# A change to a kernel

A Trainium2 kernel in raw Bass. Each change is traced through the code before it is run; then its result is given, and at the end why.

## The inputs

From the reference program:

~~~python
kernel_name = 'mk_adj_preln_d4_adj_256_8a90e8'
~~~

The reference program's inputs, by name, type and shape:

~~~text
x: float32 [2708, 256]
adj: float32 [2708, 2708]
L0_gnn_W: float32 [256, 256]
L0_gnn_a: float32 [512, 1]
L0_gnn_w_ih: float32 [768, 256]
L0_gnn_w_hh: float32 [768, 256]
L0_gnn_b_ih: float32 [768]
L0_gnn_b_hh: float32 [768]
L1_gnn_W: float32 [256, 256]
L2_gnn_W1: float32 [64, 256]
L2_gnn_W2: float32 [64, 64]
L2_gnn_W3: float32 [64, 256]
L2_gnn_U1: float32 [2, 256, 256]
L2_gnn_U2: float32 [2, 256, 256]
L2_gnn_ln_g: float32 [256]
L2_gnn_ln_b: float32 [256]
L3_gnn_W1: float32 [256, 32]
L3_gnn_W2: float32 [32, 256, 256]
L3_gnn_b: float32 [32, 256]
~~~

## The kernel

This version passes the check below. Parts that the changes do not touch are left out, as marked.

~~~python
import math
import concourse.bass as bass
from concourse import mybir
from contextlib import ExitStack
F32 = mybir.dt.float32
F16 = mybir.dt.float16
BF16 = mybir.dt.bfloat16
F8 = mybir.dt.float8e4
I32 = mybir.dt.int32
ALU = mybir.AluOpType
ACT = mybir.ActivationFunctionType
AX = mybir.AxisListType
N, D = 2708, 256
T = -(-N // 128)
NP = T * 128
DA = 64
K3 = 32
BANK = 512
# ... lines 19 to 21 left out
LCH = [(c, min(BANK, N - c)) for c in range(0, N, BANK)]
NL = len(LCH)
SH = 1024.0
LOADS = 4
# ... lines 26 to 40 left out
W3C = K3 * D // BANK
# ... lines 42 to 45 left out
def pipelined(eng, stages, count=T):
    deepest = max(lag for lag, _ in stages)
    first = deepest + deepest % 2 + 2
    pairs = (count - first) // 2
    def step(s):
        for lag, f in stages:
            if 0 <= s - lag < count:
                f(s - lag, (s - lag) % 2)
    for s in range(first):
        step(s)
    with eng.Fori(0, pairs, 1) as i:
        for u in range(2):
            for lag, f in stages:
                f(i * 2 + (first + u - lag), (first + u - lag) % 2)
    for s in range(first + 2 * pairs, count + deepest):
        step(s)
def unrolled(eng, stages, count=T):
    deepest = max(lag for lag, _ in stages)
    for s in range(count + deepest):
        for lag, f in stages:
            if 0 <= s - lag < count:
                f(s - lag, (s - lag) % 2)
# ... lines 68 to 81 left out
    def after(self, k=None):
        self.eng.wait_ge(self.sem, k or self.n)
def reuse(eng, sem, t, per=1, buffers=2):
    if not (isinstance(t, int) and t < buffers):
# ... lines 86 to 88 left out
def reuse_moved(eng, sem, t, k):
    if not (isinstance(t, int) and t < 2):
# ... lines 91 to 119 left out
def constants(core, x):
    nc = core.nc
    with nc.cleanup_on_exit(), ExitStack() as ctx:
# ... lines 123 to 125 left out
        def _(sp):
            for n in range(LOADS):
                part = slice(T * n // LOADS, T * (n + 1) // LOADS)
                sp.dma_start(core.X[:].rearrange("p (t f) -> p t f", t=T)[:, part, :],
                             x.rearrange("(t p) f -> p t f", p=128)[:, part, :]).then_inc(core.x_loaded[n], 16)
# ... lines 131 to 148 left out
def layernorm(core, name, src, relu=True, parts=False, scale_rows=None, affine=None, x_kept=None, weights=None,
              counted=0, loading=False):
    nc, X, H, HL = core.nc, core.X, core.H, core.HL
    with nc.cleanup_on_exit(), ExitStack() as ctx:
# ... lines 153 to 166 left out
        if affine is not None:
            @block.sync
            def _(sp):
                sp.dma_start(gain[:], affine.partition_broadcast(128)).then_inc(sem["affine_loaded"], 16)
                for n in range(LOADS):
                    part = slice(T * n // LOADS, T * (n + 1) // LOADS)
                    sp.dma_start(X[:].rearrange("p (t f) -> p t f", t=T)[:, part, :],
                                 x_kept.rearrange("(t p) f -> p t f", p=128)[:, part, :]).then_inc(kept_loaded[n], 16)
                if weights:
                    parts_in, split, weights_loaded = weights
                    for n in range(4):
                        blk = slice(n * KF, n * KF + KF)
                        sp.dma_start(parts_in[:, blk], split[:, blk]).then_inc(weights_loaded, 16)
        @block.vector
        def _(dve):
# ... lines 182 to 206 left out
            def low(t, k):
# ... lines 208 to 225 left out
            if parts:
                unrolled(dve, [(0, high), (1, low)])
# ... lines 228 to 237 left out
        def _(act):
# ... lines 239 to 241 left out
            def rows(t, k):
                act.activation(cols(H, t), cols(src, t), ACT.Relu if relu else ACT.Identity,
                               bias=cols(nmr, t, 1), scale=cols(rstd, t, 1)).then_inc(sem["rows_done"], 1)
# ... lines 245 to 250 left out
            unrolled(act, [(0, rows), (1, high)] if parts else [(0, rows)])
def load_weight(sp, sem, dst, dram, rows=128):
    sp.dma_start(dst[:].rearrange("p (c n) -> p c n", n=dram.shape[1]),
                 dram.rearrange("(c p) n -> p c n", p=rows)).then_inc(sem, 16)
# ... lines 255 to 266 left out
def attention_features(core, V, S, dB, dpB, dmin, W, a):
    nc, HL, idh = core.nc, core.HL, core.idh
    xt_bank, wh_bank = core.bank[0:2], core.bank[2:4]
    with nc.cleanup_on_exit(), ExitStack() as ctx:
# ... lines 271 to 286 left out
        def _(pe):
# ... lines 288 to 295 left out
            pipelined(pe, [(0, transposes), (1, product)])
            pe.wait_ge(rep_ready, 1)
            for n, (b, m) in enumerate(CHUNKS):
# ... lines 299 to 305 left out
        def _(act):
            def evacuate(t, k):
                reuse(act, wh_ready, t)
                act.wait_ge(xt_ready, t + 1)
                act.activation(xT[k][:], xt_bank[k][:, 0:D], ACT.Copy, scale=1 / SH).then_inc(xT_ready, 1)
            def rows(t, k):
                act.wait_ge(wh_ready, t + 1)
                act.activation(cols(V, t), wh_bank[k][:, 0:D], ACT.Copy).then_inc(rows_done, 1)
            pipelined(act, [(0, evacuate), (1, rows)])
            for n, (b, m) in enumerate(CHUNKS):
# ... lines 316 to 319 left out
        def _(dve):
            dve.wait_ge(loaded, 32)
            def rest(t, k):
# ... lines 323 to 330 left out
                dve.tensor_copy(S[:, bass.ds(t, 1)], sd[:, 2 * k:2 * k + 1]).then_inc(scored, 1)
                dve.tensor_copy(dcol[:, bass.ds(t, 1)], sd[:, 2 * k + 1:2 * k + 2]).then_inc(scored, 1)
            pipelined(dve, [(0, rest)])
# ... lines 334 to 341 left out
def adjacency_times(pe, ps, a8, V, start=True):
    for j in range(T):
        for part in range(2):
            last = pe.matmul(ps, a8[:, j * 128:j * 128 + 128],
                             V[:, (2 * j + part) * D:(2 * j + part) * D + D],
                             start=start and j == 0 and part == 0, stop=j == T - 1 and part == 1)
    return last
def gat_gru(core, V, S, dpB, dmin, adj, adjT8, w_ih, w_hh, b_ih, b_hh):
# ... lines 350 to 352 left out
    with nc.cleanup_on_exit(), ExitStack() as ctx:
# ... lines 354 to 367 left out
        weight_parts = [[sb(f"{n}{part}", [128, 6 * D], F16) for part in "HL"] for n in ("wih", "whh")]
        bi, bh = sb("bi", [128, 3 * D]), sb("bh", [128, 3 * D])
        A = [sb(f"A{k}", [128, NP]) for k in range(2)]
        P = [sb(f"P{k}", [128, NP]) for k in range(2)]
# ... lines 372 to 378 left out
        xH, xL = ([sb(f"x{part}{k}", [128, 2 * D], F16) for k in range(2)] for part in "HL")
# ... lines 380 to 386 left out
        def _(sp):
# ... lines 388 to 398 left out
            pipelined(sp, [(0, load), (1, store)])
# ... lines 400 to 402 left out
        def _(pool):
# ... lines 404 to 408 left out
            pipelined(pool, [(0, rows_copied)])
        @block.vector
        def _(dve):
# ... lines 412 to 414 left out
            for i, (whole, (high, low)) in enumerate(zip(weights, weight_parts)):
                dve.wait_ge(w_high, i + 1)
                dve.scalar_tensor_tensor(out=low[:], in0=whole, scalar=SG, in1=high[:], op0=ALU.mult,
                                         op1=ALU.subtract).then_inc(w_low, 1)
            dve.wait_ge(w_low, 2)
            def mask(t, k):
# ... lines 421 to 424 left out
                c(dve.tensor_copy(sk(k, 0), S[:, bass.ds(t, 1)]))
# ... lines 426 to 482 left out
            def statistics(t, k):
                dve.wait_ge(updated, t + 1)
                dve.bn_stats(cols(core.stats, t, 6), cols(X, t)).then_inc(counted, 1)
            pipelined(dve, [(3, take_product), (0, mask), (1, row_scale), (7, statistics), (6, update), (4, gates),
                            (5, candidate), (0, larger), (3, low_features), (0, probabilities)])
        @block.scalar
        def _(act):
# ... lines 490 to 492 left out
            def gentle(t, k):
                reuse(act, merged, t, buffers=1)
                act.wait_ge(small, t * 7 + 7)
                act.activation(E2[:], P[k][:, 0:N], ACT.Exp, bias=sk(k, 6), scale=SLOPE).then_inc(exp_done, 1)
            def steep(t, k):
                act.wait_ge(exp_done, t * 2 + 1)
                act.activation(P[k][:, 0:N], P[k][:, 0:N], ACT.Exp, bias=sk(k, 5)).then_inc(exp_done, 1)
# ... lines 500 to 527 left out
            pipelined(act, [*copies[0], *copies[1], (0, gentle), *copies[2], (0, steep), (3, features), *copies[3],
                            (4, sigmoids), *copies[4], (5, tanh), *copies[5]])
        @block.tensor
        def _(pe):
            pe.wait_ge(padded, 2)
            pe.wait_ge(loaded, 64)
            def transposes(t, k, n):
# ... lines 535 to 537 left out
                if not (isinstance(t, int) and t * NCH + n < 2):
# ... lines 539 to 543 left out
            def adjacency(t, k, n):
# ... lines 545 to 549 left out
                if not (isinstance(t, int) and t * NCH + n < 1):
# ... lines 551 to 574 left out
            def features(t, k):
# ... lines 576 to 578 left out
                for j, a in enumerate((hp[k], hp[k], hc[k], hc[k])):
# ... lines 580 to 582 left out
            def gates(t, k):
# ... lines 584 to 586 left out
                def times_parts(ps, sources, n, off):
                    pairs = [(x[k][:, i * D:i * D + D], weight_parts[i][part]) for i in sources
                             for x, part in ((xH, 0), (xL, 0), (xH, 1))]
                    for m, (x, w) in enumerate(pairs):
# ... lines 591 to 597 left out
            pipelined(pe, [*rounds[0], *rounds[1], (3, features), *rounds[2], *rounds[3], *rounds[4], *rounds[5],
# ... lines 599 to 614 left out
def gcn(core, adjT8, W, W2, split):
    nc, X, HL = core.nc, core.X, core.HL
    y_bank, t_bank, o_bank = core.bank[0:2], core.bank[2:4], core.bank[4:6]
    with nc.cleanup_on_exit(), ExitStack() as ctx:
# ... lines 619 to 653 left out
        def _(pe):
# ... lines 655 to 671 left out
            pipelined(pe, [(0, product), (1, transposes), (2, weight)])
        @block.scalar
        def _(act):
            def evacuate(t, k):
                reuse(act, o_ready, t)
                act.wait_ge(yt_ready, t + 1)
                act.activation(yT[k][:], t_bank[k][:, 0:D], ACT.Copy, scale=1 / SH).then_inc(yT_ready, 1)
# ... lines 679 to 684 left out
            unrolled(act, [(1, evacuate), (1, high)])
        @block.vector
        def _(dve):
# ... lines 688 to 695 left out
            def low(n, _):
# ... lines 697 to 701 left out
            def statistics(t, k):
                dve.wait_ge(added, t + 1)
                dve.bn_stats(cols(core.stats, t, 6), cols(X, t)).then_inc(counted, 1)
            unrolled(dve, [(0, scale), (2, add), (3, statistics), (2, low)])
def keys(core, name, src, kH, kL, qHL, shape, W1, W2, W3, x_kept=None, pending=None, shift=None):
# ... lines 707 to 711 left out
    MOMENT = 2 * DA + 1
# ... lines 713 to 715 left out
    with nc.cleanup_on_exit(), ExitStack() as ctx:
# ... lines 717 to 757 left out
        def _(pool):
# ... lines 759 to 765 left out
            if x_kept is not None:
# ... lines 767 to 769 left out
                pipelined(pool, [(0, shift_rows)])
        @block.tensor
        def _(pe):
# ... lines 773 to 831 left out
            for n, (b, m) in enumerate(BATCHES):
# ... lines 833 to 839 left out
        def _(act):
            def evacuate(n):
                k, (b, m) = n % 2, CHUNKS[n]
                for c in range(2):
                    if n >= 2:
                        act.wait_ge(k_ready, n - 1)
                    act.wait_ge(xt_ready, n * 2 + c + 1)
                    act.activation(xT[k][:, c * BANK:c * BANK + m * 128], t_bank[c][:, 0:m * 128], ACT.Copy,
                                   scale=1.0 if plain else 1 / SH).then_inc(xT_ready, 1)
# ... lines 849 to 854 left out
            def rows(n):
# ... lines 856 to 876 left out
            for n in range(NCH + 1):
                if n < NCH:
                    evacuate(n)
                if n > 0:
                    query_high(n - 1)
                if n < NCH:
                    first_product(n)
                    rows(n)
# ... lines 885 to 887 left out
            for n, (b, m) in enumerate(BATCHES):
# ... lines 889 to 895 left out
        def _(dve):
# ... lines 897 to 905 left out
            def keep_query(n):
# ... lines 907 to 909 left out
                part = qHL[DA:, b * 128:b * 128 + w]
                dve.scalar_tensor_tensor(out=part, in0=q_bank[DA:, 0:w], scalar=SQ, in1=part,
# ... lines 912 to 922 left out
            for n, (b, m) in enumerate(BATCHES):
                dve.wait_ge(rows_copied, n + 1)
                part = lambda o, w: s_bank[n % 4][:, 0:m * MOMENT].rearrange("p (t n) -> p t n", n=MOMENT)[:, :, o:o + w]
                q = scr[:, b * DA:(b + m) * DA].rearrange("p (t n) -> p t n", n=DA)
                dve.tensor_copy(mean[:, b:b + m].unsqueeze(2), part(2 * DA, 1))
                dve.tensor_tensor(q, q, part(DA, DA), ALU.mult).then_inc(second_done, 1)
# ... lines 929 to 942 left out
def diffusion_step(core, name, srcA, srcF, dstA, dstF, kH, kL, qHL, shape, adjT8, U1, U2, pending, evals, aim, bins,
# ... lines 944 to 947 left out
    with nc.cleanup_on_exit(), ExitStack() as ctx:
# ... lines 949 to 965 left out
        in_order = pipelined if spare is None else unrolled
        M = [core.X[:, j * NP:(j + 1) * NP] for j in range(2)]
        low, junk = sb("low", [128, N + 1]), sb("junk", [128, N // 2], BF16)
# ... lines 969 to 974 left out
        under, signs = sb("under", [128, 4]), sb("signs", [128, 4])
        top8 = sb("top8", [128, 4 * 8])
        first = [sb(f"first{q}", [128, 4]) for q in range(2)]
        second = [sb(f"second{q}", [128, 4]) for q in range(2)]
        found = [first, second][evals - 1]
# ... lines 980 to 989 left out
        rank, listed, rows = sb("rank", [128, 16]), sb("listed", [128, 16]), sb("rows", [128, 1])
# ... lines 991 to 1001 left out
        def _(sp):
# ... lines 1003 to 1014 left out
            if pending is None:
                in_order(sp, [(1, load)], T // 2)
            else:
                in_order(sp, [(1, load), (3, lambda p, q: store(p, q, 1)), (2, lambda p, q: store(p, q, 0))], T // 2)
# ... lines 1019 to 1021 left out
        def _(pool):
# ... lines 1023 to 1028 left out
            pool.memset(rows[:], 0.0).then_inc(padded, 1)
            pool.wait_ge(padded, 21)
            pool.memset(rows[0:N - (T - 1) * 128, :], 1.0).then_inc(padded, 1)
# ... lines 1032 to 1058 left out
            def excess(c, p, q, j, S):
                t, y = S[q][:, j:j + 1], S[q][:, 2 + j:3 + j]
                c(pool.tensor_scalar(y, at(signs, q, j), 0.5, N / 2, ALU.mult, ALU.add))
                c(pool.tensor_scalar(y, y, t, at(under, q, j), ALU.mult, ALU.subtract))
                c(pool.tensor_tensor(y, y, rows_of(p, q, j)[:, N:N + 1], ALU.add))
                return t, y
            def newton(p, q, j, dst, goal, done):
                pool.wait_ge(summed, (p * 2 + j) * 2 * evals + 2)
                c = begin_steps()
                t, y = excess(c, p, q, j, first)
# ... lines 1069 to 1078 left out
            def secant(p, q, j, dst, goal, done):
                pool.wait_ge(summed, (p * 2 + j) * 2 * evals + 4)
                c = begin_steps()
                t, y = excess(c, p, q, j, second)
                c(pool.tensor_tensor(pa[:], second[q][:, j:4:2], first[q][:, j:4:2], ALU.subtract))
# ... lines 1084 to 1097 left out
            if evals == 1:
                newton_0, newton_1 = ((0, lambda p, q, j=j: newton(p, q, j, final, aim, ready)) for j in range(2))
                in_order(pool, [guess_0, newton_0, guess_1, newton_1], T // 2)
            else:
# ... lines 1102 to 1104 left out
                in_order(pool, [guess_0, secant_1, newton_0, guess_1, secant_0, newton_1], T // 2)
        @block.tensor
        def _(pe):
# ... lines 1108 to 1110 left out
            def transposes(p, j, n):
# ... lines 1112 to 1115 left out
                if not (isinstance(t, int) and t * NCH + n < nb):
# ... lines 1117 to 1121 left out
            def logits(p, q, j, n):
                t = p * 2 + j
                c, m = LCH[n]
                if not (isinstance(t, int) and t * NL + n < 2):
                    pe.wait_ge(l_done, t * NL + n - 1)
                for part, k in enumerate((kH, kL)):
                    last = pe.matmul(l_bank[n % 2][:, 0:m], cols(qHL, t, 128), k[:, c:c + m],
                                     start=part == 0, stop=part == 1)
                last.then_inc(l_ready, 1)
            def neighbours(p, j, n):
                t = p * 2 + j
                ps = pvf_bank[j][:, D:]
                if n == 0:
                    moved(pe, a8_loaded, t, j)
                    reuse(pe, u_added, t)
                    core.fence(pe)
                    for part, ap in enumerate((hi, lo)):
                        pe.matmul(ps, core.idh[:], ap(srcF, t), start=part == 0, stop=False)
                for i in range(T * n // 3, T * (n + 1) // 3):
                    for part, ap in enumerate((hi, lo)):
                        pe.matmul(ps, a8[j][:, i * 128:i * 128 + 128], ap(srcF, i), start=False,
                                  stop=i == T - 1 and part == 1)
            def attend(p, j, n):
                t = p * 2 + j
                pe.wait_ge(pT_done, t * NCH + (NCH // 2 if n == 0 else NCH))
                for i in range(T * n // 2, T * (n + 1) // 2):
                    last = pe.matmul(pvf_bank[j][:, 0:D], PT[:, i * 128:i * 128 + 128], srcA[:, i * D:i * D + D],
                                     start=i == 0, stop=i == T - 1)
                if n == 1:
                    last.then_inc(pv_ready, 1)
            def turn(p, j):
                t = p * 2 + j
                reuse(pe, vT_ready, t, buffers=1)
                pe.wait_ge(taken, t * 2 + 2)
                for i, a in enumerate((va, va, vf, vf)):
                    last = pe.transpose(xt_bank[:, i * 128:i * 128 + 128],
                                        a[:, i % 2 * 128:i % 2 * 128 + 128], core.idf[:])
                last.then_inc(vt_ready, 1)
            def mix(p, j):
                t = p * 2 + j
                pe.wait_ge(vT_ready, t + 1)
                times_weight(pe, pvf_bank[j][:, 0:D], vT[:, 0:D], u2, stop=False)
                times_weight(pe, pvf_bank[j][:, 0:D], vT[:, D:], u1, start=False).then_inc(u_ready, 1)
            def all_transposes(p, j):
                for n in range(NCH):
                    transposes(p, j, n)
            def half(j, mixed):
                rows = [(2, lambda p, q, n=n: neighbours(p, j, n)) for n in range(3)]
                chunks = [(0, lambda p, q, n=n: logits(p, q, j, n)) for n in range(NL)]
                return [*chunks[0:2], rows[0], *chunks[2:4], rows[1], *chunks[4:], rows[2],
# ... lines 1172 to 1178 stand in the diff
            act.activation(u1[:], u1[:], ACT.Copy, scale=1 / SH).then_inc(scaled, 1)
            def turned(p, j, n):
                t = p * 2 + j
                b, m = CHUNKS[n]
                if n == 0:
                    reuse(act, pv_ready, t, buffers=1)
                act.wait_ge(pT_ready, t * NCH + n + 1)
                act.activation(PT[:, b * 128:(b + m) * 128], p_bank[n % len(p_bank)][:, 0:m * 128],
                               ACT.Copy).then_inc(pT_done, 1)
            def evacuate(p, q, j, n):
                t = p * 2 + j
                c, m = LCH[n]
                if n == 0 and j == 0:
                    reuse(act, p_ready, p, buffers=len(E))
                act.wait_ge(l_ready, t * NL + n + 1)
                act.activation(rows_of(p, q, j)[:, c:c + m], l_bank[n % 2][:, 0:m], ACT.Copy,
                               scale=1 / (SQ * SQ)).then_inc(l_done, 1)
            def exponentials(p, q, j):
                t = p * 2 + j
                e8 = top8[:, 16 * q + 8 * j:16 * q + 8 * j + 8]
                act.wait_ge(top8_done, t + 1)
                act.activation(at(nm, q, j), e8[:, 0:1], ACT.Copy, scale=-1.0).then_inc(neg_max, 1)
                act.wait_ge(neg_max, t + 1)
                act.activation(rows_of(p, q, j)[:, 0:N], rows_of(p, q, j)[:, 0:N], ACT.Exp, bias=at(nm, q, j),
                               accum_out=at(Z, q, j))
# ... lines 1204 to 1228 stand in the diff
                core.fence(act)
                sums(p, q, j, 1, second)
            def products(p, j):
                t = p * 2 + j
                act.wait_ge(taken, t * 2 + 2)
                if dstA is not None:
                    core.fence(act)
                    act.activation(cols(dstA, t), va[:], ACT.Copy).then_inc(v_hi, 1)
                    act.activation(hi(dstF, t), vf[:], ACT.Copy).then_inc(v_hi, 1)
                act.wait_ge(vt_ready, t + 1)
                act.activation(vT[:], xt_bank[:], ACT.Copy).then_inc(vT_ready, 1)
            def rows_turned(p, j):
                for n in range(NCH):
                    turned(p, j, n)
# ... lines 1243 to 1260 stand in the diff
                core.fence(dve)
                dve.sem_clear(sem)
                return Steps(dve, sem)
            def column(a, j):
                return a[:, j:j + 1]
            def pair(a):
                return a.rearrange("p (j e) -> p j e", j=2)
            def take(p, q, j):
                t = p * 2 + j
                reuse(dve, vt_ready, t, buffers=1)
                if dstA is not None:
                    reuse(dve, v_hi, t, 2, buffers=1)
                    reuse(dve, v_lo, t, buffers=1)
                dve.wait_ge(pv_ready, t + 1)
                core.fence(dve)
                dve.tensor_scalar(va[:], pvf_bank[j][:, 0:D], at(recips, q, j), None,
                                  ALU.mult).then_inc(taken, 1)
                dve.tensor_scalar(vf[:], pvf_bank[j][:, D:], cols(core.rdeg1, t, 1), None,
                                  ALU.mult).then_inc(taken, 1)
            def finish(p, j):
                t = p * 2 + j
                if dstA is not None:
                    dve.wait_ge(taken, t * 2 + 2)
                    dve.wait_ge(v_hi, t * 2 + 2)
                    dve.tensor_tensor(lo(dstF, t), vf[:], hi(dstF, t), ALU.subtract).then_inc(v_lo, 1)
                dve.wait_ge(u_ready, t + 1)
                if pending is None:
                    dve.tensor_tensor(cols(H, t), cols(H, t), pvf_bank[j][:, 0:D], ALU.add).then_inc(u_added, 1)
                else:
                    if not (isinstance(p, int) and p == 0):
                        dve.wait_ge(z_stored[j], p * 16)
                    core.fence(dve)
                    dve.tensor_scalar(z[j][:], pvf_bank[j][:, 0:D], 1.0, None, ALU.mult).then_inc(u_added, 1)
            def largest(p, q, j):
                dve.wait_ge(l_done, (p * 2 + j) * NL + NL)
                core.fence(dve)
                dve.max(top8[:, 16 * q + 8 * j:16 * q + 8 * j + 8], rows_of(p, q, j)[:, 0:N]).then_inc(top8_done, 1)
            def lower(s, p, q, j):
                S = final[q]
                s(dve.scalar_tensor_tensor(out=low[:], in0=rows_of(p, q, j)[:, 0:N + 1], scalar=column(S, j),
                                           in1=rows_of(p, q, j)[:, 0:N + 1], op0=ALU.is_lt, op1=ALU.mult,
                                           accum_out=S[:, 2 + j:3 + j]))
            def candidates(p, q, j):
# ... lines 1304 to 1306 left out
                for b in range(bins):
                    s(dve.max(cand[j][:, 8 * b:8 * b + 8], low[:, edges[b]:edges[b + 1]]))
# ... lines 1309 to 1312 left out
            def picked(s, tiles):
                part = lambda j, r: best[:, j * depth + r:j * depth + r + 8]
                replaced = [s.n, s.n]
                for r in range(0, depth, 8):
                    found_8 = [None, None]
                    for j in tiles:
                        s.after(replaced[j])
                        found_8[j] = s(dve.max(part(j, r), cand[j][:]))
                    if r + 8 < depth:
                        for j in tiles:
                            s.after(found_8[j])
                            replaced[j] = s(dve.match_replace(cand[j][:], part(j, r), cand[j][:], -1.0))
                s.after()
            def threshold(q, out, tiles):
                s = steps(sorting)
                y, e8 = final[q][:, 2:4], top8[:, 16 * q:16 * q + 16]
                part = lambda a, j: a[:, j * depth:j * depth + depth]
# ... lines 1330 to 1335 left out
                for j in tiles:
                    blk = slice(8 * j, 8 * j + 8)
                    s(dve.tensor_tensor_scan(out=part(run, j), data0=part(best, j), data1=part(best, j), initial=0.0,
# ... lines 1339 to 1344 left out
                for j in tiles:
                    s(dve.scalar_tensor_tensor(out=part(sel, j), in0=part(run, j), scalar=column(y, j),
                                               in1=part(best, j), op0=ALU.is_ge, op1=ALU.mult))
# ... lines 1348 to 1354 left out
            def at_or_above(c, p, q, j, t, sums, op=ALU.is_ge):
                c(dve.scalar_tensor_tensor(out=M[j][:, 0:N + 1], in0=rows_of(p, q, j)[:, 0:N + 1], scalar=t,
                                           in1=rows_of(p, q, j)[:, 0:N + 1], op0=op, op1=ALU.mult,
                                           accum_out=sums[:, j:j + 1]))
            def keep(p, q, j):
                if not (isinstance(p, int) and p == 0):
# ... lines 1361 to 1413 left out
            def number_ties(c, p, q, j):
                c(dve.tensor_scalar(low[:, 0:N], rows_of(p, q, j)[:, 0:N], column(answer[q], j), None, ALU.is_equal))
                c(dve.tensor_tensor_scan(out=low[:, 0:N], data0=low[:, 0:N], data1=low[:, 0:N], initial=0.0,
                                         op0=ALU.add, op1=ALU.bypass))
                c(dve.tensor_tensor(column(above, j), low[:, N - 1:N], column(answer[q], j), ALU.mult))
                c(dve.tensor_tensor(column(above, j), column(kept, j), column(above, j), ALU.subtract))
            def split_ties(c, p, q, j):
# ... lines 1421 to 1425 left out
                c(dve.scalar_tensor_tensor(out=low[:, 0:N], in0=rows_of(p, q, j)[:, 0:N], scalar=column(answer[q], j),
                                           in1=low[:, 0:N], op0=ALU.is_equal, op1=ALU.mult))
                c(dve.scalar_tensor_tensor(out=M[j][:, 0:N], in0=low[:, 0:N], scalar=column(quota, j),
                                           in1=M[j][:, 0:N], op0=ALU.is_lt, op1=ALU.mult,
                                           accum_out=column(kept, j)))
            def again(p, q, valid):
                s = steps(extra)
                S, P = final[q], found[q]
                t, y = S[:, 0:2], S[:, 2:4]
                s(dve.tensor_tensor(diff[:], S[:], P[:], ALU.subtract))
# ... lines 1436 to 1440 left out
                s(dve.tensor_copy(P[:], S[:]))
# ... lines 1442 to 1471 left out
            def first_ties(p, q, j):
# ... lines 1473 to 1483 left out
                c(dve.match_replace(low[:, 0:N], listed[:, 0:8], rows_of(p, q, j)[:, 0:N], 2.0))
                c(dve.match_replace(low[:, 0:N], listed[:, 8:16], low[:, 0:N], 2.0))
                c(dve.scalar_tensor_tensor(out=M[j][:, 0:N], in0=low[:, 0:N], scalar=column(answer[q], j),
# ... lines 1487 to 1500 left out
            def settle(p, q):
                valid = rows if isinstance(p, int) and p == T // 2 - 1 else None
# ... lines 1503 to 1506 left out
                with dve.If(raised(0) > 0):
                    for j in range(2):
                        with dve.If(raised(2 + j) > 0):
                            first_ties(p, q, j)
                            with dve.If(raised(4 + j) > 0):
                                general(p, q, j)
                dve.sem_clear(search)
                c = Chain(dve, search)
                c(dve.scalar_tensor_tensor(out=need[:], in0=of(Z, q), scalar=1e-12, in1=kept[:],
                                           op0=ALU.mult, op1=ALU.max))
                dve.reciprocal(of(recips, q), need[:]).then_inc(p_ready, 1)
                dve.wait_ge(p_ready, p + 1)
            dve.wait_ge(padded, 22)
            dve.memset(flags[:], 0.0).then_inc(flag, 1)
            dve.wait_ge(flag, 1)
            take_1 = (3, lambda p, q: take(p, q, 1))
            finish_1 = (3, lambda p, q: finish(p, 1))
            take_0 = (2, lambda p, q: take(p, q, 0))
            finish_0 = (2, lambda p, q: finish(p, 0))
            largest_0, largest_1 = (0, lambda p, q: largest(p, q, 0)), (0, lambda p, q: largest(p, q, 1))
            below_0, below_1 = (1, lambda p, q: below(p, q, 0)), (1, lambda p, q: below(p, q, 1))
            sort = (1, lambda p, q: threshold(q, answer[q], (0, 1)))
            sort_0, sort_1 = ((1, lambda p, q, j=j: threshold(q, answer[q], (j,))) for j in range(2))
            keep_0, keep_1 = (1, lambda p, q: keep(p, q, 0)), (1, lambda p, q: keep(p, q, 1))
            check = (1, settle)
            def statistics(p, q):
                if p == T // 2 - 1:
                    for t in range(counted):
                        if t % 2 == 0:
                            dve.wait_ge(u_added, t + 1)
                        dve.bn_stats(cols(core.stats, t, 6), cols(H, t)).then_inc(h_counted, 1)
            if evals == 1:
# ... lines 1539 to 1546 stand in the diff
    wh, wl = parts_in[:, 0:2 * KF], parts_in[:, 2 * KF:4 * KF]
    with nc.cleanup_on_exit(), ExitStack() as ctx:
        sem = lambda n: nc.alloc_semaphore(f"fil_{n}")
        sb = lambda n, s, d=F32: core.sb(f"fil_{n}", s, d, ctx)
        loaded = sem("loaded")
        xt_ready, xT_ready, xT_lo, node_ready, node_done, nb_ready, nb_done = (
            sem(n) for n in ("xt_ready", "xT_ready", "xT_lo", "node_ready", "node_done", "nb_ready", "nb_done"))
        hw_ready, weighted, scaled, x_hi, x_lo = (
            sem(n) for n in ("hw_ready", "weighted", "scaled", "x_hi", "x_lo"))
        w1, bsb = sb("w1", [128, 2 * K3]), sb("b", [K3, D])
        xT = [sb(f"xT{k}", [128, D]) for k in range(2)]
        xTh = [sb(f"xTh{k}", [128, D], F16) for k in range(2)]
        xTl = [sb(f"xTl{k}", [128, D], F16) for k in range(2)]
        node = [sb(f"node{k}", [128, K3]) for k in range(2)]
        nodeT = [sb(f"nodeT{k}", [K3, 128]) for k in range(2)]
        acc = [sb(f"acc{k}", [128, D]) for k in range(2)]
        block = ctx.enter_context(nc.Block())
        @block.sync
        def _(sp):
            load_weight(sp, loaded, w1, W1)
            sp.dma_start(bsb[:], b).then_inc(loaded, 16)
            sp.wait_ge(loaded, 32)
        @block.vector
        def _(dve):
            def lows(t, k):
                reuse(dve, hw_ready, t, W3C)
                dve.wait_ge(xT_ready, t * 2 + 2)
                dve.tensor_tensor(xTl[k][:], xt_bank[k][:, 0:D], xTh[k][:], ALU.subtract).then_inc(xT_lo, 1)
            def weigh(t, k):
                dve.wait_ge(node_done, t * 2 + 2)
                reuse(dve, x_lo, t)
                c = Chain(dve, weighted, t * K3)
                for n in range(K3):
                    ps = w_bank[n // 2 % 4][:, n % 2 * D:n % 2 * D + D]
                    if n % 2 == 0:
                        dve.wait_ge(hw_ready, t * W3C + n // 2 + 1)
                    if n == 0:
                        c(dve.tensor_scalar(acc[k][:], ps, node[k][:, 0:1], None, ALU.mult))
                    else:
                        c(dve.scalar_tensor_tensor(out=acc[k][:], in0=ps, scalar=node[k][:, n:n + 1],
                                                   in1=acc[k][:], op0=ALU.mult, op1=ALU.add))
                dve.tensor_scalar(acc[k][:], acc[k][:], SX / (SH * SW), None, ALU.mult).then_inc(scaled, 1)
            def low(t, k):
                dve.wait_ge(x_hi, t + 1)
                dve.tensor_tensor(lo(X3, t), acc[k][:], hi(X3, t), ALU.subtract).then_inc(x_lo, 1)
# ... lines 1592 to 1598 stand in the diff
                reuse(act, hw_ready, t, W3C)
                act.wait_ge(xt_ready, t + 1)
                act.activation(xT[k][:], xt_bank[k][:, 0:D], ACT.Copy, scale=1 / SH).then_inc(xT_ready, 1)
                act.activation(xTh[k][:], xt_bank[k][:, 0:D], ACT.Copy).then_inc(xT_ready, 1)
            def nodes(t, k):
                reuse(act, scaled, t)
                act.wait_ge(node_ready, t + 1)
                act.activation(node[k][:], n_bank[k][:, 0:K3], ACT.Copy).then_inc(node_done, 1)
                act.activation(nodeT[k][:], n_bank[k][0:K3, 128:256], ACT.Copy).then_inc(node_done, 1)
            def high(t, k):
                act.wait_ge(scaled, t + 1)
                core.fence(act)
                act.activation(hi(X3, t), acc[k][:], ACT.Copy).then_inc(x_hi, 1)
            pipelined(act, [(0, features), (1, nodes), (2, high)])
        @block.tensor
        def _(pe):
            pe.wait_ge(loaded, 32)
            def transposes(t, k):
                reuse(pe, xT_lo, t)
                transpose_parts(pe, xt_bank[k], HL, t, core.idh).then_inc(xt_ready, 1)
            def nodes(t, k):
                reuse(pe, nb_done, t)
                pe.wait_ge(xT_ready, t * 2 + 2)
                times_weight(pe, n_bank[k][:, 0:K3], xT[k], w1, K3)
                for c in range(2):
                    last = pe.matmul(n_bank[k][0:K3, 128:256], w1[:, c * K3:c * K3 + K3],
                                     xT[k][:, c * 128:c * 128 + 128], start=c == 0, stop=c == 1)
                last.then_inc(node_ready, 1)
# ... lines 1627 to 1637 stand in the diff
                        x, blk = slice(c * 128, c * 128 + 128), slice(c * KF + n * BANK, c * KF + (n + 1) * BANK)
                        pe.matmul(w_bank[n % 4][:], xTh[k][:, x], wh[:, blk], start=c == 0, stop=False)
# ... lines 1640 to 1646 stand in the diff
        sem = lambda n: nc.alloc_semaphore(f"out_{n}")
        a8_loaded, stored = ([sem(f"{n}{k}") for k in range(2)] for n in ("a8_loaded", "stored"))
        ready, summed, finished = sem("ready"), sem("summed"), sem("finished")
        a8 = [core.sb(f"out_a8{k}", [128, NP], F8, ctx) for k in range(2)]
        y = [core.sb(f"out_y{k}", [128, D], F32, ctx) for k in range(2)]
        block = ctx.enter_context(nc.Block())
        @block.sync
        def _(sp):
            def load(t, k):
                reuse(sp, ready, t)
                sp.dma_start(a8[k][:].bitcast(F16), adjT8[bass.ds(t * 128, 128), :]).then_inc(a8_loaded[k], 16)
            def store(t, k):
                sp.wait_ge(finished, t + 1)
                sp.dma_start(out[bass.ds(t * 128, 128), :], y[k][:]).then_inc(stored[k], 16)
            pipelined(sp, [(0, load), (2, store)])
            for t in (T - 2, T - 1):
                moved(sp, stored, t, t % 2)
        @block.tensor
        def _(pe):
            def product(t, k):
                reuse(pe, summed, t)
                moved(pe, a8_loaded, t, k)
                core.fence(pe)
                adjacency_times(pe, core.bank[k][:, 0:D], a8[k], X3).then_inc(ready, 1)
            pipelined(pe, [(0, product)])
        @block.vector
        def _(dve):
            def add(t, k):
                reuse_moved(dve, stored, t, k)
                dve.wait_ge(ready, t + 1)
                dve.scalar_tensor_tensor(out=y[k][:], in0=core.bank[k][:, 0:D], scalar=1 / SX,
                                         in1=cols(H, t), op0=ALU.mult, op1=ALU.add).then_inc(summed, 1)
# ... lines 1679 to 1681 left out
            pipelined(dve, [(0, add)])
def build(nc, x, adj, L0_W, L0_a, L0_w_ih, L0_w_hh, L0_b_ih, L0_b_hh, L1_W, L2_W1, L2_W2, L2_W3, L2_U1, L2_U2,
          L2_g, L2_b, L3_W1, L3_W2, L3_b, out):
    with ExitStack() as whole:
# ... lines 1686 to 1690 left out
        with ExitStack() as ctx:
            V = core.sb("V", [128, T * D], F32, ctx)
            S, dmin, dpB = (core.sb(n, [128, m], F32, ctx) for n, m in (("S", T), ("dmin", 1), ("dpB", NP)))
            layernorm(core, "ln0", core.X, parts=True, loading=True)
            with ExitStack() as c:
                attention_features(core, V, S, core.sb("dB", [128, NP], F32, c), dpB, dmin, L0_W, L0_a)
            gat_gru(core, V, S, dpB, dmin, adj, adjT8, L0_w_ih, L0_w_hh, L0_b_ih, L0_b_hh)
        degrees(core)
        layernorm(core, "ln1", core.X, parts=True, scale_rows=core.dinv, counted=T)
        split = nc.dram_tensor("split", [128, 4 * KF], F16, kind="Internal").ap()
# ... lines 1701 to 1712 left out
        with ExitStack() as ctx:
            parts_in = core.sb("parts_in", [128, 4 * KF], F16, ctx)
            weights_loaded = ctx.enter_context(nc.semaphore("weights_loaded"))
            layernorm(core, "ln2b", core.H, relu=False, affine=L2_g, x_kept=x_kept,
                      weights=(parts_in, split, weights_loaded), counted=T - 3)
            layernorm(core, "ln3", core.X, parts=True, counted=T)
            X3 = core.sb("X3", [128, T * 2 * D], F16, ctx)
            filters(core, X3, L3_W1, parts_in, weights_loaded, L3_b)
            gather(core, X3, adjT8, out)
def kernel(**inputs):
# ... lines 1723 to 1727 left out
    rows = lambda a: np.ascontiguousarray(a)
# ... lines 1729 to 1751 left out
    for name, a in arrays.items():
        fed[f"in_{name}"] = rows(a)
# ... lines 1754 to 1757 left out
~~~

## The check

Each version is built for the chip and then run in the instruction-level simulator with its race detector on. The run must end, and the outputs must be finite and agree with the reference within bounds. A version can fail by a data race, a semaphore race, a deadlock, NaN or inf, wrong values, a read of memory that it has not written, or a refusal by the build. The simulator fills memory that was never written with NaN and refuses most reads of bytes that still belong to an earlier tile.

## Change 1, to the kernel above

~~~diff
--- before.py
+++ after.py
@@ -1172,7 +1172,17 @@
                         (2, lambda p, q: all_transposes(p, j)), (mixed, lambda p, q: turn(p, 1 - j)),
                         (2, lambda p, q: attend(p, j, 0)), (mixed, lambda p, q: mix(p, 1 - j)),
                         (2, lambda p, q: attend(p, j, 1))]
-            in_order(pe, [*half(0, 3), *half(1, 2)], T // 2)
+            def half_ahead(j):
+                following, lag = 1 - j, 1 - j
+                chunks = [(lag, lambda p, q, n=n: logits(p, q, following, n)) for n in range(NL)]
+                rows = [(3 - j, lambda p, q, n=n: neighbours(p, following, n)) for n in range(3)]
+                return [(3, lambda p, q: all_transposes(p, j)), (4 - j, lambda p, q: turn(p, following)),
+                        *chunks[0:2], (3, lambda p, q: attend(p, j, 0)), (4 - j, lambda p, q: mix(p, following)),
+                        *chunks[2:4], (3, lambda p, q: attend(p, j, 1)), *chunks[4:], *rows]
+            if evals == 1:
+                in_order(pe, [*half(0, 3), *half(1, 2)], T // 2)
+            else:
+                in_order(pe, [*half_ahead(0), *half_ahead(1)], T // 2)
         @block.scalar
         def _(act):
             act.wait_ge(loaded, 32)
@@ -1204,25 +1214,32 @@
                 act.activation(e8, e8, ACT.Exp, bias=at(nm, q, j))
                 act.wait_ge(mass_ready, t + 1)
                 act.activation(at(mass, q, j), at(mass, q, j), ACT.Exp, scale=-1.0).then_inc(exp_done, 1)
-            def sums(p, q, j, r, S):
+            def sums(p, q, j, r, S, which=(0, 1)):
                 t = p * 2 + j
-                for i, (func, a) in enumerate(((ACT.Relu, under), (ACT.Sign, signs))):
+                for i in which:
+                    func, a = ((ACT.Relu, under), (ACT.Sign, signs))[i]
                     n = 2 * r + i
                     if not (isinstance(t, int) and t == 0 and n == 0):
                         act.wait_ge(summed, t * 2 * evals + n)
                         core.fence(act)
                     act.activation(junk[:].bitcast(F8), rows_of(p, q, j)[:, 0:N], func, bias=S[q][:, j:j + 1], scale=-1.0,
                                    saturate=False, accum_out=at(a, q, j)).then_inc(summed, 1)
-            def first_sums(p, q, j):
+            def first_relu(p, q, j):
                 t = p * 2 + j
                 act.wait_ge(guessed, t * 2 + 1)
                 act.activation(first[q][:, j:j + 1], at(chance, q, j), ACT.Exp).then_inc(begun, 1)
                 act.wait_ge(begun, t * 2 + 1)
                 core.fence(act)
-                sums(p, q, j, 0, first)
+                sums(p, q, j, 0, first, (0,))
+            def first_sign(p, q, j):
+                t = p * 2 + j
+                sums(p, q, j, 0, first, (1,))
                 act.wait_ge(guessed, t * 2 + 2)
                 act.activation(at(bell, q, j), at(bell, q, j), ACT.Exp,
                                scale=0.5 / QUANTILE ** 2).then_inc(begun, 1)
+            def first_sums(p, q, j):
+                first_relu(p, q, j)
+                first_sign(p, q, j)
             def second_sums(p, q, j):
                 t = p * 2 + j
                 act.wait_ge(aimed, t + 1)
@@ -1243,18 +1260,23 @@
             def all_evacuated(p, q, j):
                 for n in range(NL):
                     evacuate(p, q, j, n)
-            products_0, products_1 = (2, lambda p, q: products(p, 0)), (3, lambda p, q: products(p, 1))
-            turned_0, turned_1 = ((2, lambda p, q, j=j: rows_turned(p, j)) for j in range(2))
-            logits_0, logits_1 = ((0, lambda p, q, j=j: all_evacuated(p, q, j)) for j in range(2))
-            exponentials_0, exponentials_1 = ((0, lambda p, q, j=j: exponentials(p, q, j)) for j in range(2))
-            first_0, first_1 = ((0, lambda p, q, j=j: first_sums(p, q, j)) for j in range(2))
-            second_0, second_1 = (0, lambda p, q: second_sums(p, q, 0)), (1, lambda p, q: second_sums(p, q, 1))
+            def half_ahead(j):
+                following, lag = 1 - j, 1 - j
+                chunks = [(lag, lambda p, q, n=n: evacuate(p, q, following, n)) for n in range(NL)]
+                return [(3, lambda p, q: rows_turned(p, j)), (4 - j, lambda p, q: products(p, following)),
+                        (1, lambda p, q: exponentials(p, q, j)), *chunks[0:2],
+                        (2 - j, lambda p, q: second_sums(p, q, following)), *chunks[2:4],
+                        (1, lambda p, q: first_relu(p, q, j)), *chunks[4:], (1, lambda p, q: first_sign(p, q, j))]
             if evals == 1:
+                products_0, products_1 = (2, lambda p, q: products(p, 0)), (3, lambda p, q: products(p, 1))
+                turned_0, turned_1 = ((2, lambda p, q, j=j: rows_turned(p, j)) for j in range(2))
+                logits_0, logits_1 = ((0, lambda p, q, j=j: all_evacuated(p, q, j)) for j in range(2))
+                exponentials_0, exponentials_1 = ((0, lambda p, q, j=j: exponentials(p, q, j)) for j in range(2))
+                first_0, first_1 = ((0, lambda p, q, j=j: first_sums(p, q, j)) for j in range(2))
                 in_order(act, [logits_0, turned_0, products_1, exponentials_0, first_0,
                                 logits_1, turned_1, products_0, exponentials_1, first_1], T // 2)
             else:
-                in_order(act, [logits_0, turned_0, products_1, exponentials_0, second_1, first_0,
-                                logits_1, turned_1, products_0, exponentials_1, second_0, first_1], T // 2)
+                in_order(act, [*half_ahead(0), *half_ahead(1)], T // 2)
         @block.vector
         def _(dve):
             def steps(sem):
@@ -1539,8 +1561,8 @@
                 in_order(dve, [take_1, below_0, largest_0, below_1, finish_1,
                                 take_0, sort, keep_0, largest_1, keep_1, finish_0, check], T // 2)
             else:
-                in_order(dve, [take_1, largest_0, below_0, finish_1, sort_0, keep_0,
-                                (2, statistics), take_0, largest_1, below_1, finish_0, sort_1, keep_1, check], T // 2)
+                in_order(dve, [take_1, largest_0, below_0, sort_0, finish_1, keep_0,
+                                (2, statistics), take_0, largest_1, below_1, sort_1, finish_0, keep_1, check], T // 2)
 def filters(core, X3, W1, parts_in, weights_loaded, b):
     nc, H, HL = core.nc, core.H, core.HL
     xt_bank, n_bank, w_bank = core.bank[0:2], core.bank[2:4], core.bank[4:8]
@@ -1592,7 +1614,7 @@
             def bias(t, k):
                 dve.wait_ge(nb_ready, t + 1)
                 dve.tensor_scalar(cols(H, t), n_bank[k][:, D:], 1.0, None, ALU.mult).then_inc(nb_done, 1)
-            pipelined(dve, [(2, bias), (2, weigh), (3, low), (0, lows)])
+            pipelined(dve, [(2, weigh), (2, bias), (3, low), (0, lows)])
         @block.scalar
         def _(act):
             def features(t, k):
@@ -1627,11 +1649,12 @@
             def bias(t, k):
                 pe.wait_ge(node_done, t * 2 + 2)
                 pe.matmul(n_bank[k][:, D:], nodeT[k][:], bsb[:], start=True, stop=True).then_inc(nb_ready, 1)
-            def products(t, k):
-                pe.wait_ge(xT_lo, t + 1)
-                if isinstance(t, int) and t == 0:
-                    pe.wait_ge(weights_loaded, 64)
-                for n in range(W3C):
+            def products(t, k, part):
+                if part == 0:
+                    pe.wait_ge(xT_lo, t + 1)
+                    if isinstance(t, int) and t == 0:
+                        pe.wait_ge(weights_loaded, 64)
+                for n in range(W3C * part // 2, W3C * (part + 1) // 2):
                     if not (isinstance(t, int) and t * W3C + n < 4):
                         pe.wait_ge(weighted, t * K3 + 2 * n - 6)
                     for c in range(2):
@@ -1640,7 +1663,8 @@
                         pe.matmul(w_bank[n % 4][:], xTh[k][:, x], wl[:, blk], start=False, stop=False)
                         last = pe.matmul(w_bank[n % 4][:], xTl[k][:, x], wh[:, blk], start=False, stop=c == 1)
                     last.then_inc(hw_ready, 1)
-            pipelined(pe, [(0, transposes), (1, nodes), (2, bias), (2, products)])
+            pipelined(pe, [(0, transposes), (2, lambda t, k: products(t, k, 0)), (1, nodes), (2, bias),
+                           (2, lambda t, k: products(t, k, 1))])
 def gather(core, X3, adjT8, out):
     nc, X, H = core.nc, core.X, core.H
     with nc.cleanup_on_exit(), ExitStack() as ctx:
~~~

### Trace

1. Hunks in order.
- PE (diffusion_step): for `evals` other than 1, `half_ahead` reorders transposes, turn, logits, attend, mix and neighbours. It touches `l_bank`, `pvf_bank`, `xt_bank`, `p_bank`, `l_done`, `u_added`, `pT_done`, `vT_ready`.
- ACT: `sums` gains `which`; `first_sums` splits into `first_relu` and `first_sign` (`summed`, `begun`, `guessed`, `junk`).
- ACT order: `half_ahead`, lags 0 to 4 (`E`, `p_ready`, `l_done`).
- DVE: `sort_0` and `sort_1` go before `finish_1` and `finish_0`.
- filters DVE: `weigh` goes before `bias`.
- filters PE: `products` is cut in two around `nodes` and `bias` (`w_bank`, `hw_ready`, `weighted`, `n_bank`).

2. PE order. At step s, half 0 issues transposes(s-3,0), turn(s-4,1), logits(s-1,1), attend(s-3,0), mix(s-4,1), neighbours(s-3,1). Half 1 issues transposes(s-3,1), turn(s-3,0), logits(s,0), attend(s-3,1), mix(s-3,0), neighbours(s-2,0). In tile numbers logits go 2s-1, 2s; neighbours 2s-5, 2s-4; attend 2s-6, 2s-5. All counters therefore still rise in order.

3. Do two accumulation groups now overlap in one PSUM bank? `pvf_bank[j]` holds attend/mix in `0:D` and neighbours in `D:`, one 2 KiB bank. The Trainium skill says a first matmul clears the written bits of the whole bank on its quadrants, so the groups must not be open together. For j=0: neighbours(s-2,0) closes at the end of step s; attend(s-2,0) opens in half 0 of step s+1; its mix comes in half 1; the next neighbours comes after that. For j=1: neighbours(s-3,1) ends half 0 and attend(s-3,1) opens in half 1. Work that lands between attend parts goes to the other j's bank. The neighbours overwrite is held by `reuse(pe, u_added, t)`; the body of `reuse` is partly left out, but with two buffers its use implies count t-1, the finish of tile t-2. Its mix precedes it on PE.

4. ACT order and `summed`. Half 0 at step s: exponentials(2s-2), second(2s-3), relu and sign(2s-2). Half 1: exponentials(2s-1), second(2s-2), relu and sign(2s-1). With `evals` 2, the wait `t * 2 * evals + n` is 4t+n. Tile 0 runs relu unwaited, sign at 1, second at 2 and 3; tile 1 starts at 4. That is one serial order, so `junk` is never written by two unfinished instructions. `first_relu` keeps the `guessed` wait at 2t+1 and the `begun` wait; `first_sign` keeps 2t+2. Pool `newton` waits 4t+2, which sign still supplies. ACT performs exponentials(t), second(t-1), first(t), the sequence Pool's list already matches: guess_0, secant_1, newton_0. Pool's lags are left out, but its tile order agrees.

5. Deadlock between `evacuate` and `settle`? `reuse(act, p_ready, p, buffers=len(E))` is the tightest link. The length is left out; take 2. Then evacuate(s,0), in ACT half 1 of step s, needs settle(s-2), the end of DVE step s-1. Follow that DVE step:
- take_1(s-4,1): attend was in PE step s-1.
- largest_0(s-1,0): evacuated in ACT step s-1, half 1.
- below_0 and sort_0(s-2,0): second_sums(s-2,0) was in ACT step s-1, half 1.
- finish_1(s-4,1): mix is in PE step s, half 0, after turn, two logits chunks and the first attend part. ACT products(s-4,1) comes second in half 0 and needs only `taken` and `vt_ready`.
- keep_0(s-2,0): its wait is partly left out; the transposes of (s-3,0) open PE step s.
- take_0(s-3,0): attend in PE half 0.
- largest_1(s-1,1): chunks of ACT half 0, whose exponentials(s-1,0) need only largest_0 from DVE in the printed waits.
- below_1(s-2,1): second_sums(s-2,1) is in ACT step s, half 0.
- finish_0(s-3,0): mix in PE half 1, considered next.

6. Does that mix wait for the blocked evacuation? Before it PE issues `chunks[0:2]` of logits(s,0), t=2s. They wait `l_done` at 2s·6-1 and 2s·6, both met by evacuate(s-1,1) in ACT half 0. Chunk 2 is the first that needs a new evacuation, and it stands after mix. On ACT, rows_turned(s-3,1), products(s-3,0) and exponentials(s-1,1) all stand before the first chunk; exponentials needs top8 from largest_1, which precedes finish_0 on DVE. So settle(s-2) is reached and the ring opens.

7. First and last trips. PE step 0 has only logits(0,0). At step 2, with that length of 2, evacuate(2,0) needs settle(0) in DVE step 1; second_sums(0,1), lag 2, runs in ACT step 2, half 0, before it. At the end, below_1(10,1) in DVE step 11 needs second_sums(10,1) in ACT step 12, after products(8,1), whose take_1 opens that DVE step. If `in_order` is `pipelined`, deepest 4 gives first 6, pairs 2, loop steps 6 to 9; at lag 4 p starts at 2, so the first-tile guards are never hit symbolically.

8. Lifetimes in the shifted ACT work. top8, Z, nm and the sums are indexed by q. Tile p+2 enters only after largest_0(p+2), which stands in DVE step p+2, after settle(p) in step p+1. `recips[q]` is read by take_1(p) in DVE step p+3, ahead of settle(p+2). `vT` is rewritten after turn(t), which follows mix(t-1) on PE. `PT` is held by `pv_ready`.

9. Sort directly behind below: does `cand` or the clear of `sorting` lose an order? The removed neighbour, finish, carries waits on `u_ready`, which follow take and not below, so finish never ordered below's writes for sort. `threshold` opens with `steps(sorting)`: fence, then clear. The tail of `below` and the body of `fence` are left out; nothing printed loses an edge.

10. filters. `W3C` is 16; parts cover n 0 to 7 and 8 to 15. PE step s: transposes(s), products0(s-2), nodes(s-1), bias(s-2), products1(s-2). Part 0 from n=4 waits `weighted` t·32+2; weigh(t) needs node_done 2t+2 from nodes(t), issued in PE step t+1, before. With DVE's old order, bias(t) ahead of weigh(t) would need PE bias, which stands behind part 0, a cycle; the DVE swap removes it. nodes(s-1) needs nb_done of s-3, after weigh(s-3), fed by products1(s-3) in step s-1.

11. Reuse in filters. t=1, n=0 waits 26, exactly the columns 24 and 25 of bank 0. xT is rewritten after hw_ready (t-1)·16, so after products1(t-2), behind nodes(t-2). nodeT is rewritten after nodes(t), which saw nb_done of t-2. `xT_lo` and `weights_loaded` are waited in part 0 and PE keeps matmuls in program order, as the skill states.

12. Weighing: no fault follows from printed lines. The riskiest access is evacuate(s,0) into `E`, held by `reuse(act, p_ready, p, buffers=len(E))`; progress to it rests on mix standing before chunk 2. Residual doubt lies in the left-out Pool and DVE lines. The forecast is a pass.

Verdict before the run: it passes the check (chance of passing: 82 in 100).

### Result

The version passed the check. It also gave the right result on a Trainium2 chip.

## Why change 1 passed

A near version deadlocked:

~~~text
DeadlockException: Deadlock detected!
simulate(): machine quiescent with 41 timeline(s) still parked — deadlock:
  core 0 I-28366: parked on SemWait { wait: SyncWait { sync_type: semaphore, id: 115, ant_name: Some("fil_nb_ready"), wait_mode: sem_ge_imm, wait_value: Some(1), wait_reg: None }, receive_overhead_ns: 7 }
  core 0 I-29368: parked on SemWait { wait: SyncWait { sync_type: semaphore, id: 117, ant_name: Some("fil_hw_ready"), wait_mode: sem_ge_imm, wait_value: Some(16), wait_reg: None }, receive_overhead_ns: 4 }
[cut]
~~~

From that version to this one:

~~~diff
--- before.py
+++ after.py
@@ -1615,5 +1615,5 @@
                 dve.wait_ge(nb_ready, t + 1)
                 dve.tensor_scalar(cols(H, t), n_bank[k][:, D:], 1.0, None, ALU.mult).then_inc(nb_done, 1)
-            pipelined(dve, [(2, bias), (2, weigh), (3, low), (0, lows)])
+            pipelined(dve, [(2, weigh), (2, bias), (3, low), (0, lows)])
         @block.scalar
         def _(act):
~~~

The easiest place to break is the filters stage, where the change cuts the tensor engine's `products` in two and puts the first half ahead of `bias`. Part 0 covers n 0 to 7. For tile 0 it waits from n = 4 on at `pe.wait_ge(weighted, t * K3 + 2 * n - 6)`, which is 2 at n = 4. `weighted` rises only inside the vector engine's `weigh`, which must therefore not stand behind anything that needs the matmul `bias`.

The line that secures this is `pipelined(dve, [(2, weigh), (2, bias), (3, low), (0, lows)])`. `weigh(0)` consumes the first banks and part 0 goes on. `nodes(1)` and the matmul `bias(0)` follow, and part 1 finishes the columns.

The near version differs only in that list, with `bias` first. Its message shows a wait on `fil_nb_ready` at 1, which is the vector engine's `bias(0)`. The wait on `fil_hw_ready` at 16 is likely the scalar engine's `features(2)`, from `reuse(act, hw_ready, t, W3C)`. The tensor engine's wait on `weighted` is not in the printed part; the code puts it at n = 4.

The old kernel could keep `bias` first because its tensor list issued `bias` before all of `products`. The rule comes from the code: each engine's list is issued in order, so a wait blocks what stands behind it.

The trace in hindsight. The forecast was right. Step 10 decided it: it predicted that the old vector order would be "a cycle", and the near version deadlocked with `fil_nb_ready` waiting for 1, as that cycle implies.

Step 3 is false in "Work that lands between attend parts goes to the other j's bank": `mix` does, but `chunks[2:4]` also stand there and write `l_bank`. The closing of the written-bits question survives.

Step 3 rested on the unseen body of `reuse`, step 5 on a guessed `len(E)` of 2, left-out parts of `keep` and the unprinted source of `mass_ready`, for which `exponentials` also waits, and step 9 on `below`, whose definition is not printed at all, and the left-out body of `fence`. The pass settles those doubts for the simulator's run; the chip run gave the right result.

To carry over. When a matmul loop that waits for its consumer is split and its first part is moved ahead of another stage, check on the consumer's engine that the work freeing its banks does not stand behind a wait for the overtaken stage.
